# A change to a kernel

A Trainium2 kernel in raw Bass. Each change is traced through the code before it is run; then its result is given, and at the end why.

## The inputs

From the reference program:

~~~python
kernel_name = 'mk_vit_tower_cls_d2_tok_img256_r4_427aee'
~~~

The reference program's inputs, by name, type and shape:

~~~text
x: float32 [4, 3, 64, 64]
cls_tok: float32 [1, 1, 64]
L0_tok_ln1_g: float32 [192]
L0_tok_ln1_b: float32 [192]
L0_tok_W1: float32 [192, 64]
L0_tok_b1: float32 [64]
L0_tok_ln2_g: float32 [64]
L0_tok_ln2_b: float32 [64]
L0_tok_Wp1: float32 [64, 64]
L0_tok_bp1: float32 [64]
L0_tok_lnp_g: float32 [64]
L0_tok_lnp_b: float32 [64]
L0_tok_Wp2: float32 [64, 64]
L0_tok_bp2: float32 [64]
L0_attn_log_lambda_real: float32 [64]
L0_attn_lambda_imag: float32 [64]
L0_attn_log_dt: float32 [64]
L0_attn_B: float32 [64, 64]
L0_attn_C_real: float32 [64, 64]
L0_attn_C_imag: float32 [64, 64]
L0_ffn_Wq_pk: float32 [64, 512]
L0_ffn_pk_keys: float32 [2, 64, 8, 32]
L0_ffn_Wq: float32 [64, 512]
L0_ffn_keys_table: float32 [32768, 64]
L0_ffn_values_table: float32 [32768, 64]
L0_ffn_Wo: float32 [512, 64]
L1_attn_W1: float32 [64, 64]
L1_attn_W2: float32 [64, 64]
L1_attn_bias: float32 [64]
L1_attn_memory_weights: float32 [41, 64]
L1_ffn_Wr: float32 [64, 8]
L1_ffn_br: float32 [8]
L1_ffn_W1: float32 [8, 64, 64]
L1_ffn_b1: float32 [8, 64]
L1_ffn_g1: float32 [8, 64]
L1_ffn_be1: float32 [8, 64]
L1_ffn_m1: float32 [8, 64]
L1_ffn_v1: float32 [8, 64]
L1_ffn_W2: float32 [8, 64, 64]
L1_ffn_b2: float32 [8, 64]
L1_ffn_g2: float32 [8, 64]
L1_ffn_be2: float32 [8, 64]
L1_ffn_m2: float32 [8, 64]
L1_ffn_v2: float32 [8, 64]
L1_ffn_Wo: float32 [8, 64, 64]
L1_ffn_bo: float32 [8, 64]
~~~

## The kernel

This version passes the check below. Parts that the changes do not touch are left out, as marked.

~~~python
from collections import namedtuple
from contextlib import ExitStack
import concourse.bass as bass
from concourse import mybir
ALU = mybir.AluOpType
ACT = mybir.ActivationFunctionType
AX = mybir.AxisListType.X
F32 = mybir.dt.float32
BF16 = mybir.dt.bfloat16
NB = 4
D = 64
SEG = 64
REP = 3
T = 1 + REP * SEG
TOK = NB * SEG
FLAT = NB * (T - 1) + 1
CLS = FLAT - 1
TIMED = NB * T
HALF_F = [(0, 2 * (T - 1)), (2 * (T - 1), FLAT)]
HALF_T = [(0, 2 * T), (2 * T, TIMED)]
PATCH = 192
PC = PATCH // 2
EPS = 1e-5
TOP_LINKS = 13
BN_EPS = 1e-3
H = 8
NK = 64
TOPK = 16
DK = 32
GUARD = 60.0
SLACK = float(2 ** -22)
NEG = -3.0e38
STAIR = [TOPK // (a + 1) for a in range(TOPK)]
NCAND = sum(STAIR)
WIDE = FLAT + FLAT % 2
WH = WIDE // 2
TILE = 128
NTILE = (FLAT - 1) // TILE
JH = 32
CH = 16
GRP = 4
NTG = 2 * CH // GRP
ND, NE, NW = 4, 2, 4
TAPS = 40
PAIRS = (TAPS + 2) // 2
E_ = 8
EP = E_ // 2
C64 = dict(tok_b1=0, ln2_g=1, ln2_b=2, bp1=3, lnp_g=4, lnp_b=5, bp2=6, cls=7, l1_bias=8, m0=9,
           Wp1=10, Wp2=74, BT2=138, W1=266, W2=330, Wr=394, end=402)
C128 = dict(lr=0, li=1, ldt=2, CriT=3, CirT=67, end=131)
CC = dict(ident=0, m0=TILE, m1=2 * TILE, end=2 * TILE + T)
MOE_P = 10
SEMS = """
# ... lines 54 to 56 left out
ssm_exp ssm_n2 ssm_rn ssm_r2 ssm_r ssm_r0 ssm_rinv ssm_ri2 ssm_phase ssm_wc ssm_bx ssm_g ssm_q ssm_q2 ssm_y res_flat
pk_m pk_mc identb_ready sel_ready xst_ready sim_done sims_ready cut_e cut_es s0p_ready zinv_ready
s1h s1r s1m s1p_ready s0q_ready settled tr0_done tr0_read trz_done trz_read tr1_done tr1_read even_ready
b_ready d_ready e_ready w_ready w_used acc_read
tab0 tab1 tab2 tab3 tab4 tab5 tab6 tab7
timed_ready wst_ready kvh_ready q_done q_ready qk_done sc_ready nm_ready p_exp rec_ready p_ready pt_done pt_ready
vw_done vw_ready pv_done res_att
fir_w fir_pad fir_in fir_tot fir_tb fir_tbs fir_done res_fir
bn_sd bn_rec bn_ready
moe_feat moe_log moe_nm moe_le moe_gate moe_gt moe_gts moe_gb moe_gbs moe_h1 moe_a1 moe_h2 moe_a2 moe_w2g moe_y out_ready
out_done
""".split()
Semaphores = namedtuple("Semaphores", SEMS)
LN_SEMS = ("mean", "xc", "sq", "var", "std", "out")
LnSemaphores = namedtuple("LnSemaphores", LN_SEMS)
def tower(nc, xT, tokp, p64, p128, const, sel, pkw, table, wqo, fir, moe, moe_w, out):
    with ExitStack() as ctx:
        def sb(name, shape, dt=F32):
            return ctx.enter_context(nc.sbuf_tensor(name, shape, dt))
        ps = ctx.enter_context(nc.psum_tensor("ps", [128, 8, 512], F32))
        s = Semaphores(*[ctx.enter_context(nc.semaphore(n)) for n in SEMS])
        LN_BASE = dict(ln2=0, lnp=1, lns=2, lnf=3, lna=5, lnm=7)
        ln = LnSemaphores(*[ctx.enter_context(nc.semaphore("ln_" + n)) for n in LN_SEMS])
        kv = sb("kv", [128, H, WIDE])
        zbc = sb("zbc", [128, H, WIDE])
# ... lines 82 to 114 left out
        def col(name, n=1):
            return p64_sb[:, C64[name]:C64[name] + n]
        def par(name, n=1):
            return p128_sb[:, C128[name]:C128[name] + n]
        ident = const_sb[:, CC["ident"]:CC["ident"] + 128]
        mask0 = const_sb[:, CC["m0"]:CC["m0"] + TILE]
        mask1 = const_sb[0:T - TILE, CC["m1"]:CC["m1"] + T]
# ... lines 122 to 155 left out
        d_sb, e_sb, w_sb = ring[:, 0:ND], ring[:, ND:ND + NE], ring[:, ND + NE:ND + NE + NW]
        tab_in = [s.tab0, s.tab1, s.tab2, s.tab3, s.tab4, s.tab5, s.tab6, s.tab7]
        x2t = sb("x2t", [D, TIMED])
        rest = sb("rest", [D, TIMED])
        wqo_sb = sb("wqo_sb", [128, H, D])
        wst = sb("wst", [128, D])
        kvh = sb("kvh", [128, NB, T])
        q_sb = sb("q_sb", [D, NB, T])
        a0 = sb("a0", [TILE, NB, TILE])
        a1 = sb("a1", [T - TILE, NB, T])
        amax = sb("amax", [TILE, 2, NB])
        asum = sb("asum", [TILE, 2, NB])
        arec = sb("arec", [TILE, 2, NB])
        pt0 = sb("pt0", [TILE, NB, TILE])
        pt1 = sb("pt1", [TILE, NB, T - TILE])
        pt2 = sb("pt2", [T - TILE, NB, T - TILE])
        vw0 = sb("vw0", [TILE, NB, D])
        vw1 = sb("vw1", [T - TILE, NB, D])
        def settle(eng):
            eng.sem_inc(s.settled, 1)
# ... lines 176 to 193 left out
        def link(ins):
            nlink[0] += 1
            ins.then_inc(s.dve_chain, 1)
            dve.wait_ge(s.dve_chain, nlink[0])
        def ln_pe(k, src, ready, need, parts, banks):
            for i, (a, b) in enumerate(parts):
                pe.wait_ge(ready, need[i])
                nc.tensor.matmul(ps[0:D, banks[0] + i, 0:b - a], ones64[:], src[:, a:b],
                                 start=True, stop=True).then_inc(ln.mean, 1)
            for i, (a, b) in enumerate(parts):
                pe.wait_ge(ln.sq, LN_BASE[k] + i + 1)
                nc.tensor.matmul(ps[0:D, banks[1] + i, 0:b - a], ones64[:], lnw[:, 1, a:b],
                                 start=True, stop=True).then_inc(ln.var, 1)
        def ln_act(k, parts, banks):
            for i, (a, b) in enumerate(parts):
                act.wait_ge(ln.xc, LN_BASE[k] + i + 1)
                nc.scalar.activation(lnw[:, 1, a:b], lnw[:, 0, a:b], ACT.Square).then_inc(ln.sq, 1)
            for i, (a, b) in enumerate(parts):
                act.wait_ge(ln.var, LN_BASE[k] + i + 1)
                nc.scalar.activation(lnw[:, 2, a:b], ps[0:D, banks[1] + i, 0:b - a], ACT.Sqrt,
                                     bias=eps_sb[0:D, 0:1]).then_inc(ln.std, 1)
        def ln_dve(k, src, dst, parts, banks, affine=None):
            for i, (a, b) in enumerate(parts):
                dve.wait_ge(ln.mean, LN_BASE[k] + i + 1)
                nc.vector.tensor_tensor(lnw[:, 0, a:b], src[:, a:b], ps[0:D, banks[0] + i, 0:b - a],
                                        ALU.subtract).then_inc(ln.xc, 1)
            for i, (a, b) in enumerate(parts):
                dve.wait_ge(ln.std, LN_BASE[k] + i + 1)
                link(nc.vector.reciprocal(lnw[:, 2, a:b], lnw[:, 2, a:b]))
                last = nc.vector.tensor_tensor(dst[:, a:b], lnw[:, 0, a:b], lnw[:, 2, a:b], ALU.mult)
                if affine:
                    link(last)
                    last = nc.vector.tensor_scalar(dst[:, a:b], dst[:, a:b], affine[0], affine[1],
                                                   ALU.mult, ALU.add)
                last.then_inc(ln.out, 1)
# ... lines 229 to 252 left out
        def _(pool):
            n = [0]
            def pl(ins):
                n[0] += 1
                ins.then_inc(s.pool_chain, 1)
                pool.wait_ge(s.pool_chain, n[0])
# ... lines 259 to 264 left out
            def c(k):
                return sp_[:, k:k + 1]
            tt, ts, stt = nc.gpsimd.tensor_tensor, nc.gpsimd.tensor_scalar, nc.gpsimd.scalar_tensor_tensor
            pool.wait_ge(s.in_p128, 16)
            pool.wait_ge(s.ssm_exp, 2)
            pl(ts(c(DT), c(DT), 0.005, 0.1, ALU.max, ALU.min))
            pl(tt(c(AR), c(DT), c(EL), ALU.mult))
# ... lines 272 to 277 left out
            pl(tt(c(N2), c(OM), c(OM), ALU.mult))
            tt(c(N2), c(N2), c(AI2), ALU.add).then_inc(s.ssm_n2, 1)
            pl(tt(c(T1), c(AR2), c(AI2), ALU.add))
            pl(ts(c(T1), c(T1), -1.0, 1.0, ALU.mult, ALU.add))
            pl(tt(c(BRE), c(DT), c(OM), ALU.mult))
            pl(tt(c(BIM), c(DT), c(AI), ALU.mult))
            pool.wait_ge(s.ssm_rn, 1)
            pl(tt(c(ARE), c(T1), c(RN), ALU.mult))
            pl(tt(c(AIM), c(AI), c(RN), ALU.mult))
# ... lines 287 to 290 left out
            pl(tt(c(T1), c(AIM), c(AIM), ALU.mult))
            tt(c(R2), c(R2), c(T1), ALU.add).then_inc(s.ssm_r2, 1)
            pool.wait_ge(s.ssm_rinv, 1)
            pl(tt(c(T1), c(R2), c(RI), ALU.mult))
            pl(tt(c(R), c(R), c(T1), ALU.add))
            ts(c(R), c(R), 0.5, None, ALU.mult).then_inc(s.ssm_r, 1)
            pool.wait_ge(s.ssm_ri2, 1)
            pl(nc.gpsimd.memset(ph[:, 0, 0:1], 1.0))
            pl(nc.gpsimd.memset(ph[:, 1, 0:1], 0.0))
# ... lines 300 to 313 left out
            for lo, a, b, neg in ((0, BRE, BIM, False), (D, BIM, BRE, True)):
# ... lines 315 to 317 left out
                last = tt(pin[q, :], pin[q, :], pin2[q, :], ALU.subtract if neg else ALU.add)
                pl(last) if lo == 0 else last.then_inc(s.ssm_phase, 1)
            pool.wait_ge(s.ssm_phase, 1)
            pl(ts(wcs[0:D, 0, :], p128_sb[0:D, C128["CriT"]:C128["CriT"] + D], 1.0, None, ALU.mult))
            pl(ts(wcs[D:128, 0, :], p128_sb[D:128, C128["CriT"]:C128["CriT"] + D], -1.0, None, ALU.mult))
            ts(wcs[:, 1, :], par("CirT", D), -1.0, None, ALU.mult).then_inc(s.ssm_wc, 1)
            pool.wait_ge(s.ssm_g, NB)
            nc.gpsimd.memset(vq[:, 1, CLS:CLS + 1], 0.0)
            tt(vq[:, 1, 0:CLS].rearrange("p (b t) -> p b t", b=NB), g_sb[:, :, 1:T],
               ph[:, 1, 1:T].unsqueeze(1).broadcast_to([128, NB, T - 1]), ALU.mult).then_inc(s.ssm_q2, 1)
            nc.gpsimd.memset(s0t[:, :, FLAT:WIDE], -1.0)
            nc.gpsimd.memset(s1t[:, :, FLAT:WIDE], 0.0).then_inc(s.even_ready, 1)
            def pieces(u, n, rows):
                pool.wait_ge(s.s1h, n + 1)
                pool.wait_ge(s.s1p_ready, n + 1)
                tt(s1r[0:rows], sim[0:rows, u, H:2 * H].rearrange("p h (j k) -> p (h j) k", j=2),
                   s1p[0:rows, u, :, 0], ALU.subtract).then_inc(s.s1r, 1)
                pool.wait_ge(s.s1m, n + 1)
                tt(s1p[0:rows, u, :, 2], s1r[0:rows], s1p[0:rows, u, :, 1], ALU.subtract).then_inc(s.s1p_ready, 1)
                pool.wait_ge(s.s0p_ready, n + 1)
                tt(s0p[0:rows, u, :, 1], sim[0:rows, u, 0:H], cut[0:rows, 2].unsqueeze(2).broadcast_to([rows, H, NK]),
                   ALU.subtract).then_inc(s.s0q_ready, 1)
            pool.sem_inc(s.s1p_ready, 1)
            with pool.Fori(0, NTILE // 2) as i:
                for u in range(2):
                    pieces(u, 2 * i + u, TILE)
            pieces(0, NTILE, 1)
            pool.wait_ge(s.bn_rec, 1)
            prm = moe_sb[:].rearrange("p a (l k) -> p a l k", l=2)
            pl(tt(bn[:, 0], prm[:, :, :, 1], bn[:, 0], ALU.mult))
            pl(tt(bn[:, 2], prm[:, :, :, 0], prm[:, :, :, 3], ALU.subtract))
            pl(tt(bn[:, 2], bn[:, 2], bn[:, 0], ALU.mult))
            tt(bn[:, 1], bn[:, 2], prm[:, :, :, 2], ALU.add).then_inc(s.bn_ready, 1)
            pool.wait_ge(s.in_fir, 16)
            pool.wait_ge(s.w_used, NW + H * 2 * CH)
            nc.gpsimd.memset(xpad[:, :, 0:TAPS + 1], 0.0)
            pl(ts(firm, fir_sb[:, 0:PAIRS], fir_sb[:, PAIRS:PAIRS + 1], None, ALU.subtract))
# ... lines 355 to 359 left out
        def _(act_):
# ... lines 361 to 365 left out
            act.wait_ge(s.in_p128, 16)
            nc.scalar.activation(sp_[:, 0:1], par("lr"), ACT.Exp).then_inc(s.ssm_exp, 1)
            nc.scalar.activation(sp_[:, 1:2], par("ldt"), ACT.Exp).then_inc(s.ssm_exp, 1)
            act.wait_ge(s.tok_var, 1)
            nc.scalar.activation(tk[:, 2, 0], ps[0:PC, 1, 0:TOK], ACT.Sqrt, bias=eps_sb[0:PC, 0:1]).then_inc(s.tok_std, 1)
            act.wait_ge(s.in_p64, 16)
            act.wait_ge(s.tok_z, 1)
            nc.scalar.activation(tz[:, 0], ps[0:D, 2, 0:TOK], ACT.Identity, bias=col("tok_b1")).then_inc(s.tok_zb, 1)
            nc.scalar.copy(u_sb[:, TOK:TOK + 1], col("cls")).then_inc(s.cls_ready, 1)
            act.wait_ge(s.ssm_r2, 1)
            nc.scalar.activation(sp_[:, 13:14], sp_[:, 12:13], ACT.Sqrt).then_inc(s.ssm_r0, 1)
# ... lines 377 to 380 left out
            act.wait_ge(ln.out, LN_BASE["lnp"] + 1)
            nc.scalar.activation(tz[:, 4], tz[:, 3], ACT.Exp, scale=-1.0).then_inc(s.silu_e, 1)
            act.wait_ge(s.tok_o, 1)
            nc.scalar.activation(u_sb[:, 0:TOK], ps[0:D, 0, 0:TOK], ACT.Identity, bias=col("bp2")).then_inc(s.tok_ready, 1)
            ln_act("lns", [(0, TOK + 1)], (1, 2))
            act.wait_ge(s.in_sel, 16)
            nc.scalar.copy(sel_sb[:], sel_in).then_inc(s.sel_ready, 1)
            act.wait_ge(s.in_moe, 16)
            nc.scalar.activation(bn[:, 3], moe_sb[:].rearrange("p a (l k) -> p a l k", l=2)[:, :, :, 4], ACT.Sqrt,
                                 bias=eps_sb[:, 1:2]).then_inc(s.bn_sd, 1)
            act.wait_ge(s.in_const, 16)
            nc.scalar.copy(identb[:], ident).then_inc(s.identb_ready, 1)
            mv = m_sb[:].rearrange("p (g q k) -> p g q k", g=4, q=4)
            for q in range(4):
# ... lines 395 to 397 left out
            ln_act("lnf", HALF_F, (3, 5))
            def stage_tile(u, lo, rows):
                nc.scalar.copy(xst[:, u, 0:rows], x2[:, lo]).then_inc(s.xst_ready, 1)
            def scores_out(u, n, rows):
                act.wait_ge(s.sim_done, n + 1)
                for k in range(2):
                    nc.scalar.copy(sim[0:rows, u, 8 * k:8 * k + 8], ps[0:rows, k, :].rearrange("p (h k) -> p h k", k=NK)
                                   ).then_inc(s.sims_ready, 1)
                act.wait_ge(s.sims_ready, 2 * n + 2)
                nc.scalar.copy(s1p[0:rows, u, :, 0], sim[0:rows, u, H:2 * H].rearrange("p h (j k) -> p (h j) k", j=2)
                               ).then_inc(s.s1h, 1)
                act.wait_ge(s.s1r, n + 1)
                nc.scalar.copy(s1p[0:rows, u, :, 1], s1r[0:rows]).then_inc(s.s1m, 1)
            def turned_out(n, lo, rows):
                act.wait_ge(s.cut_e, n + 1)
                nc.scalar.activation(ez[0:rows, 1], ez[0:rows, 0], ACT.Exp).then_inc(s.cut_es, 1)
                act.wait_ge(s.tr0_done, n + 1)
                nc.scalar.copy(s0t[:, :, lo], ps[:, 2:4, :].rearrange("p a (h k) -> p (a h) k", h=4)[:, :, 0:rows]
                               ).then_inc(s.tr0_read, 1)
                act.wait_ge(s.tr1_done, n + 1)
                nc.scalar.copy(s1t[:, :, lo], ps[0:3 * JH, 6:8, :].bitcast(BF16).rearrange("p a (h k) -> p (a h) k", h=8)[:, :, 0:rows]
                               ).then_inc(s.tr1_read, 1)
                act.wait_ge(s.trz_done, n + 1)
                nc.scalar.copy(zbc[:, :, lo], ps[:, 4:6, :].rearrange("p a (h k) -> p (a h) k", h=4)[:, :, 0:rows]
                               ).then_inc(s.trz_read, 1)
            act.wait_ge(ln.out, LN_BASE["lnf"] + 2)
            stage_tile(0, slice(0, TILE), TILE)
# ... lines 425 to 433 left out
            scores_out(1, n + 1, TILE)
            turned_out(n, slice(n * TILE, n * TILE + TILE), TILE)
            stage_tile(0, slice(CLS, FLAT), 1)
            scores_out(0, NTILE, 1)
            turned_out(n + 1, slice(n * TILE + TILE, CLS), TILE)
            turned_out(NTILE, slice(CLS, FLAT), 1)
            with act.Fori(0, H) as h:
                for c in range(2 * CH):
                    act.wait_ge(s.d_ready, h * 2 * CH + c + 1)
                    nc.scalar.activation(e_sb[:, c % NE], d_sb[:, c % ND], ACT.Exp).then_inc(s.e_ready, 1)
                act.wait_ge(s.w_used, NW + (h + 1) * 2 * CH)
                nc.scalar.copy(kv[:, bass.ds(h, 1), :].rearrange("p o (a n) -> p (o a) n", a=2),
                               ps[:, 4:6, 0:WH]).then_inc(s.acc_read, 1)
            act.wait_ge(s.in_wqo, 16)
            act.sem_inc(s.vw_done, 1)
            with act.Fori(0, H) as h:
                act.wait_ge(s.vw_done, h + 1)
                nc.scalar.copy(wst[:].unsqueeze(1), wqo_sb[:, bass.ds(h, 1), :]).then_inc(s.wst_ready, 1)
                act.wait_ge(s.q_done, h + 1)
                nc.scalar.mul(q_sb[:].rearrange("p b t -> p (b t)").rearrange("p (a n) -> p a n", a=2),
                              ps[0:D, 0:2, 0:2 * T], float(D) ** -0.5).then_inc(s.q_ready, 1)
                act.wait_ge(s.nm_ready, h + 1)
                for b in range(NB):
                    nc.scalar.activation(a0[:, b], a0[:, b], ACT.Exp, bias=amax[:, 0, b:b + 1],
                                         accum_out=asum[:, 0, b:b + 1])
                    last = nc.scalar.activation(a1[:, b], a1[:, b], ACT.Exp, bias=amax[0:T - TILE, 1, b:b + 1],
                                                accum_out=asum[0:T - TILE, 1, b:b + 1])
                last.then_inc(s.p_exp, 1)
                act.wait_ge(s.pt_done, h + 1)
                nc.scalar.copy(pt0[:], ps[:, 5, :].rearrange("p (b i) -> p b i", b=NB))
                nc.scalar.copy(pt1[:], ps[:, 6, 0:NB * (T - TILE)].rearrange("p (b i) -> p b i", b=NB))
                nc.scalar.copy(pt2[:], ps[0:T - TILE, 7, 0:NB * (T - TILE)].rearrange("p (b i) -> p b i", b=NB)
                               ).then_inc(s.pt_ready, 1)
            ln_act("lna", HALF_T, (2, 4))
            act.wait_ge(s.fir_w, 1)
            for a in range(2):
                act.wait_ge(ln.out, LN_BASE["lna"] + a + 1)
                nc.scalar.copy(xpad[0:D, 2 * a:2 * a + 2, TAPS:TAPS + T],
                               xl[:, 2 * a * T:(2 * a + 2) * T].rearrange("p (b t) -> p b t", b=2)).then_inc(s.fir_in, 1)
            act.wait_ge(s.fir_tb, 1)
# ... lines 474 to 481 left out
            for p in range(EP):
# ... lines 483 to 489 left out
                if p == 0:
                    act.wait_ge(s.moe_gt, 1)
                    nc.scalar.copy(gt[:], ps[0:E_, 7, 0:T]).then_inc(s.moe_gts, 1)
                    act.wait_ge(s.moe_gb, 1)
                    nc.scalar.copy(gb.rearrange("p (c a) t -> p c (a t)", c=2), ps[:, 6:8, 0:2 * T]).then_inc(s.moe_gbs, 1)
        @block.vector
        def _(dve_):
# ... lines 497 to 507 left out
            for c in range(2):
                nc.vector.tensor_scalar(tk[:, 3, c], tk[:, 3, c], tokp_sb[:, c:c + 1], tokp_sb[:, 2 + c:3 + c],
                                        ALU.mult, ALU.add).then_inc(s.tok_xn, 1)
            dve.wait_ge(s.ssm_n2, 1)
            nc.vector.reciprocal(sp_[:, 8:9], sp_[:, 7:8]).then_inc(s.ssm_rn, 1)
            dve.wait_ge(s.in_p64, 16)
            ln_dve("ln2", tz[:, 0], tz[:, 1], [(0, TOK)], (3, 4), (col("ln2_g"), col("ln2_b")))
            dve.wait_ge(s.ssm_r0, 1)
            link(nc.vector.tensor_scalar(sp_[:, 20:21], sp_[:, 13:14], 1e-30, None, ALU.max))
            nc.vector.reciprocal(sp_[:, 14:15], sp_[:, 20:21]).then_inc(s.ssm_rinv, 1)
            ln_dve("lnp", tz[:, 2], tz[:, 3], [(0, TOK)], (6, 7), (col("lnp_g"), col("lnp_b")))
            dve.wait_ge(s.ssm_r, 1)
            link(nc.vector.tensor_scalar(sp_[:, 20:21], sp_[:, 13:14], 1e-30, None, ALU.max))
            nc.vector.reciprocal(sp_[:, 14:15], sp_[:, 20:21]).then_inc(s.ssm_ri2, 1)
            dve.wait_ge(s.silu_e, 1)
            link(nc.vector.tensor_scalar(tz[:, 4], tz[:, 4], 1.0, None, ALU.add))
# ... lines 524 to 564 left out
            def shaped(ap):
                return ap.rearrange("p (b t) -> p b t", b=NB)
# ... lines 567 to 571 left out
            def best_tile(u, n, rows):
                k = [0]
                sm, tp = sim[0:rows, u], top[0:rows]
                def lk(ins):
                    k[0] += 1
                    ins.then_inc(s.top_chain, 1)
                    dve.wait_ge(s.top_chain, n * TOP_LINKS + k[0])
                    settle(dve)
# ... lines 580 to 629 left out
                lk(nc.vector.reduce_sum(cut[0:rows, 0], ez[0:rows, 1], AX))
                nc.vector.reciprocal(zinv[0:rows, u], cut[0:rows, 0]).then_inc(s.zinv_ready, 1)
                assert k[0] == TOP_LINKS
            with dve.Fori(0, NTILE // 2) as i:
# ... lines 634 to 637 left out
            dve.wait_ge(s.even_ready, 1)
            dve.wait_ge(s.tr0_read, NTILE + 2)
            def add(h, c):
                dve.wait_ge(s.b_ready, h * 2 * CH + c + 1)
                nc.vector.tensor_tensor(d_sb[:, c % ND].rearrange("p (a n) -> p a n", a=2),
                                        ps[:, 2 * (c % 2):2 * (c % 2) + 2, 0:WH],
                                        s0t[:, bass.ds(h, 1), :].rearrange("p o (a n) -> p (o a) n", a=2),
                                        ALU.add).then_inc(s.d_ready, 1)
            def weigh(h, c):
                dve.wait_ge(s.e_ready, h * 2 * CH + c + 1)
                dve.wait_ge(s.w_used, h * 2 * CH + c + 1)
                nc.vector.scalar_tensor_tensor(w_sb[:, c % NW], d_sb[:, c % ND], 0.0, e_sb[:, c % NE],
                                               ALU.is_ge, ALU.mult).then_inc(s.w_ready, 1)
            def head(h, last):
                for c in range(2 * CH):
                    if c < 2 * CH - 1:
                        add(h, c + 1)
                    elif not last:
                        add(h + 1, 0)
                    weigh(h, c)
            add(0, 0)
            with dve.Fori(0, H - 1) as h:
                head(h, False)
            head(H - 1, True)
            with dve.Fori(0, H) as h:
                dve.wait_ge(s.acc_read, h + 2)
                dve.wait_ge(s.trz_read, NTILE + 2)
                kh, zh = kv[:, bass.ds(h, 1), :], zbc[:, bass.ds(h, 1), :]
                nc.vector.tensor_tensor(kvh[:, :, 1:T], kh[:, :, 0:CLS].rearrange("p o (b t) -> p (o b) t", b=NB),
                                        zh[:, :, 0:CLS].rearrange("p o (b t) -> p (o b) t", b=NB), ALU.mult)
                nc.vector.tensor_tensor(kvh[:, :, 0:1], kh[:, :, CLS:FLAT].broadcast_to([128, NB, 1]),
                                        zh[:, :, CLS:FLAT].broadcast_to([128, NB, 1]), ALU.mult).then_inc(s.kvh_ready, 1)
                dve.wait_ge(s.qk_done, h + 1)
                nc.vector.tensor_tensor(a0[:], ps[:, 2, :].rearrange("p (b j) -> p b j", b=NB),
                                        mask0.unsqueeze(1).broadcast_to([TILE, NB, TILE]), ALU.add)
                n1 = T - TILE
                nc.vector.tensor_tensor(a1[:].rearrange("p (a b) j -> p a b j", a=2),
                                        ps[0:n1, 3:5, 0:2 * T].rearrange("p a (b j) -> p a b j", b=2),
                                        mask1.unsqueeze(1).unsqueeze(1).broadcast_to([n1, 2, 2, T]),
                                        ALU.add).then_inc(s.sc_ready, 1)
                dve.wait_ge(s.sc_ready, h + 1)
                nc.vector.tensor_reduce(amax[:, 0], a0[:], AX, ALU.max, negate=True)
                nc.vector.tensor_reduce(amax[0:n1, 1], a1[:], AX, ALU.max, negate=True).then_inc(s.nm_ready, 1)
                dve.wait_ge(s.p_exp, h + 1)
                nc.vector.reciprocal(arec[:, 0], asum[:, 0])
                nc.vector.reciprocal(arec[0:n1, 1], asum[0:n1, 1]).then_inc(s.rec_ready, 1)
                dve.wait_ge(s.rec_ready, h + 1)
                nc.vector.tensor_tensor(a0[:], a0[:], arec[:, 0].unsqueeze(2).broadcast_to([TILE, NB, TILE]), ALU.mult)
                nc.vector.tensor_tensor(a1[:], a1[:], arec[0:n1, 1].unsqueeze(2).broadcast_to([n1, NB, T]),
                                        ALU.mult).then_inc(s.p_ready, 1)
                dve.wait_ge(s.vw_done, h + 2)
                nc.vector.tensor_copy(vw0[:], ps[:, 2, 0:NB * D].rearrange("p (b e) -> p b e", b=NB))
                nc.vector.tensor_copy(vw1[:], ps[0:n1, 3, 0:NB * D].rearrange("p (b e) -> p b e", b=NB)
                                      ).then_inc(s.vw_ready, 1)
                dve.wait_ge(s.pv_done, h + 1)
                rv = rest[:].rearrange("p (a n) -> p a n", a=2)
                nc.vector.tensor_tensor(rv, rv, ps[0:D, 0:2, 0:2 * T], ALU.add).then_inc(s.res_att, 1)
            ln_dve("lna", rest, xl, HALF_T, (2, 4))
            dve.wait_ge(s.fir_w, 1)
            for a in range(2):
                dve.wait_ge(ln.out, LN_BASE["lna"] + a + 1)
                nc.vector.tensor_copy(xpad[D:128, 2 * a:2 * a + 2, TAPS + 1:TAPS + T],
                                      xl[:, 2 * a * T:(2 * a + 2) * T].rearrange("p (b t) -> p b t", b=2)[:, :, 0:T - 1]
                                      ).then_inc(s.fir_pad, 1)
            link(nc.vector.reduce_sum(tot[:, 0], shaped(xl), AX))
            nc.vector.tensor_scalar(tot[:, 1], tot[:, 0], col("m0"), None, ALU.mult).then_inc(s.fir_tot, 1)
            dve.wait_ge(s.fir_tbs, 1)
            for b in range(NB):
# ... lines 706 to 708 left out
                nc.vector.scalar_tensor_tensor(r, ps[0:D, b // 2, (b % 2) * T:(b % 2 + 1) * T], tot[:, 2, b:b + 1], r,
                                               ALU.add, ALU.add).then_inc(s.res_fir, 1)
            ln_dve("lnm", rest, xl, HALF_T, (2, 4))
            dve.wait_ge(ln.out, LN_BASE["lnm"] + 2)
            nc.vector.reduce_sum(feat[:], shaped(xl).rearrange("p b t -> p t b"), AX).then_inc(s.moe_feat, 1)
            dve.wait_ge(s.moe_log, 1)
            for f, rows in ((0, TILE), (1, T - TILE)):
# ... lines 716 to 733 left out
        def _(pe_):
# ... lines 735 to 764 left out
            for i, (a, b) in enumerate(HALF_F):
                mm(ps[0:D, 1 + i, 0:b - a], wcs[:, 0, :], vq[:, 0, a:b], start=True, stop=False)
                mm(ps[0:D, 1 + i, 0:b - a], wcs[:, 1, :], vq[:, 1, a:b], start=False, stop=True).then_inc(s.ssm_y, 1)
            pe.wait_ge(s.in_keys, 16)
            pe.wait_ge(s.silu_out, 1)
# ... lines 770 to 777 left out
            ln_pe("lnf", res, s.res_flat, [1, 2], HALF_F, (3, 5))
            def scores(u, n, rows):
                pe.wait_ge(s.xst_ready, n + 1)
                pe.wait_ge(s.sims_ready, 2 * n)
                for k in range(2):
                    last = mm(ps[0:rows, k, :], xst[:, u, 0:rows], m_sb[:, 512 * k:512 * k + 512], start=True, stop=True)
                last.then_inc(s.sim_done, 1)
            def turn(u, n, rows):
# ... lines 786 to 799 left out
                pe.wait_ge(s.zinv_ready, n + 1)
                pe.wait_ge(s.trz_read, n + 1)
                for h in range(H):
                    last = mm(ps[:, 4 + h // 4, (h % 4) * 128:(h % 4) * 128 + rows],
# ... lines 804 to 820 left out
            pe.wait_ge(s.even_ready, 1)
            pe.wait_ge(s.trz_read, NTILE + 2)
            def spread(h, c, free):
                if free:
                    pe.wait_ge(s.d_ready, h * 2 * CH + c - 1)
                for a in range(2):
                    last = mm(ps[:, 2 * (c % 2) + a, 0:WH], sel_sb[:, c % CH],
                              s1t[:, bass.ds(2 * h + c // CH, 1), a * WH:(a + 1) * WH], start=True, stop=True)
                last.then_inc(s.b_ready, 1)
            def gather(h, c):
                if c == 0:
                    pe.wait_ge(s.acc_read, h + 1)
                if c % GRP == 0:
                    pe.wait_ge(tab_in[c // GRP], 16 * (h + 1))
                pe.wait_ge(s.w_ready, h * 2 * CH + c + 1)
                for a in range(2):
                    last = mm(ps[:, 4 + a, 0:WH], tab_sb[:, c // GRP, c % GRP], w_sb[:, c % NW, a * WH:(a + 1) * WH],
                              start=(c == 0), stop=(c == 2 * CH - 1))
                last.then_inc(s.w_used, 1)
            def pe_head(h, last):
                for c in range(2 * CH):
                    if c < 2 * CH - 3:
                        spread(h, c + 3, True)
                    elif not last:
                        spread(h + 1, c - (2 * CH - 3), True)
                    gather(h, c)
            pe.sem_inc(s.acc_read, 1)
            spread(0, 0, False)
            spread(0, 1, False)
            spread(0, 2, True)
            with pe.Fori(0, H - 1) as h:
                pe_head(h, False)
            pe_head(H - 1, True)
            n1 = T - TILE
            pe.wait_ge(s.timed_ready, 2)
            pe.sem_inc(s.res_att, 1)
            with pe.Fori(0, H) as h:
                pe.wait_ge(s.wst_ready, h + 1)
                pe.wait_ge(s.res_att, h + 1)
                settle(pe)
                for a, (lo, hi) in enumerate(HALF_T):
                    last = mm(ps[0:D, a, 0:2 * T], wst[0:D], x2t[:, lo:hi], start=True, stop=True)
                last.then_inc(s.q_done, 1)
                pe.wait_ge(s.q_ready, h + 1)
                pe.wait_ge(s.kvh_ready, h + 1)
                for b in range(NB):
                    mm(ps[:, 2, b * TILE:(b + 1) * TILE], q_sb[:, b, 0:TILE], kvh[0:D, b, 0:TILE], start=True, stop=True)
                for b in range(NB):
                    last = mm(ps[0:n1, 3 + b // 2, (b % 2) * T:(b % 2) * T + T], q_sb[:, b, TILE:T], kvh[0:D, b],
                              start=True, stop=True)
                last.then_inc(s.qk_done, 1)
                pe.wait_ge(s.sc_ready, h + 1)
                for b in range(NB):
                    mm(ps[:, 2, b * D:(b + 1) * D], kvh[D:128, b, 0:TILE], wst[D:128], start=True, stop=True)
                for b in range(NB):
                    last = mm(ps[0:n1, 3, b * D:(b + 1) * D], kvh[D:128, b, TILE:T], wst[D:128], start=True, stop=True)
                last.then_inc(s.vw_done, 1)
                pe.wait_ge(s.p_ready, h + 1)
                for b in range(NB):
                    nc.tensor.transpose(ps[:, 5, b * TILE:(b + 1) * TILE], a0[:, b], ident)
                    nc.tensor.transpose(ps[:, 6, b * n1:(b + 1) * n1], a1[:, b, 0:TILE], ident[0:n1, 0:n1])
                    last = nc.tensor.transpose(ps[0:n1, 7, b * n1:(b + 1) * n1], a1[:, b, TILE:T], ident[0:n1, 0:n1])
                last.then_inc(s.pt_done, 1)
                pe.wait_ge(s.pt_ready, h + 1)
                pe.wait_ge(s.vw_ready, h + 1)
                settle(pe)
                for b in range(NB):
                    y = ps[0:D, b // 2, (b % 2) * T:(b % 2) * T + T]
                    mm(y[:, 0:TILE], vw0[:, b], pt0[:, b], start=True, stop=True)
                    mm(y[:, TILE:T], vw0[:, b], pt1[:, b], start=True, stop=False)
                    last = mm(y[:, TILE:T], vw1[:, b], pt2[:, b], start=False, stop=True)
                last.then_inc(s.pv_done, 1)
            ln_pe("lna", rest, s.res_att, [H + 1, H + 1], HALF_T, (2, 4))
            pe.wait_ge(s.fir_w, 1)
            for a in range(2):
                pe.wait_ge(s.fir_in, a + 1)
                pe.wait_ge(s.fir_pad, a + 1)
                for k in range(PAIRS):
                    last = mm(ps[0:D, a, 0:2 * T], firw[:, k], xpad[:, 2 * a:2 * a + 2, TAPS - 2 * k:TAPS - 2 * k + T],
# ... lines 900 to 907 left out
            def layer1(p):
                if p:
                    pe.wait_ge(s.moe_a1, p)
                for a, (lo, hi) in enumerate(HALF_T):
                    last = mm(ps[:, a, 0:2 * T], w1m[:, p * 128:(p + 1) * 128], xl[:, lo:hi], start=True, stop=True)
                last.then_inc(s.moe_h1, 1)
# ... lines 914 to 945 left out
def layouts(inp):
# ... lines 947 to 951 left out
    two = lambda v: v.reshape(2, PC, -1).transpose(1, 0, 2).reshape(PC, -1)
    a["tokp"] = np.concatenate([two(f["L0_tok_ln1_g"]), two(f["L0_tok_ln1_b"]), two(f["L0_tok_W1"])], axis=1)
    c1 = lambda v: v.reshape(D, 1)
    BT = f["L0_attn_B"].T
# ... lines 956 to 983 left out
    both = lambda v: np.concatenate([v, v])
# ... lines 985 to 1002 left out
def kernel(**inputs):
# ... lines 1004 to 1009 left out
    for name, a in layouts(inputs).items():
        arrays[f"in_{name}"] = a
        args[name] = nc.dram_tensor(f"in_{name}", a.shape, _mybir.dt.from_np(a.dtype), kind="ExternalInput").ap()
    out = nc.dram_tensor("out", (D, TIMED), F32, kind="ExternalOutput").ap()
# ... lines 1014 to 1017 left out
~~~

## The check

Each version is built for the chip and then run in the instruction-level simulator with its race detector on. The run must end, and the outputs must be finite and agree with the reference within bounds. A version can fail by a data race, a semaphore race, a deadlock, NaN or inf, wrong values, a read of memory that it has not written, or a refusal by the build. The simulator fills memory that was never written with NaN and refuses most reads of bytes that still belong to an earlier tile. The race detector takes semaphore waits and drains, with what follows from them, as order. Queue order serves between TensorE's matmuls and transposes, except in the row-tile case below; on another engine it does not order a compute instruction's write after an earlier compute instruction's read, whatever the distance. It also counts as data races, when nothing orders them, two engines on one PSUM bank and 32-partition quadrant, reads included; two matmuls from different row tiles of one tiling mode into one bank and quadrant; and two Pool instructions in which different Q7 cores both read or both write the same 16 partitions, the cores being counted from each operand's start partition. A wait on an engine's compute instruction covers its earlier compute instructions. Most reads of SBUF or PSUM bytes last written under another tensor's name are refused, padding included.

## Change 1, to the kernel above

~~~diff
--- before.py
+++ after.py
@@ -41,6 +41,10 @@
 GRP = 4
 NTG = 2 * CH // GRP
 ND, NE, NW = 4, 2, 4
+HALF_CH = CH
+Q_AT, QK_AT, PT_AT, Y_AT = 0, 2, 10, 12
+QS_AT, VW_AT, EXP_AT, PTS_AT = 2, 5, 7, 12
+MASK_AT, REC_AT, RES_AT = 4, 8, 14
 TAPS = 40
 PAIRS = (TAPS + 2) // 2
 E_ = 8
@@ -60,7 +64,7 @@
 b_ready d_ready e_ready w_ready w_used acc_read
 tab0 tab1 tab2 tab3 tab4 tab5 tab6 tab7
 timed_ready wst_ready kvh_ready q_done q_ready qk_done sc_ready nm_ready p_exp rec_ready p_ready pt_done pt_ready
-vw_done vw_ready pv_done res_att
+vw_ready pv_done res_att
 fir_w fir_pad fir_in fir_tot fir_tb fir_tbs fir_done res_fir
 bn_sd bn_rec bn_ready
 moe_feat moe_log moe_nm moe_le moe_gate moe_gt moe_gts moe_gb moe_gbs moe_h1 moe_a1 moe_h2 moe_a2 moe_w2g moe_y out_ready
@@ -342,6 +346,20 @@
                 for u in range(2):
                     pieces(u, 2 * i + u, TILE)
             pieces(0, NTILE, 1)
+            with pool.Fori(0, H) as h:
+                pool.wait_ge(s.acc_read, h + 2)
+                pool.wait_ge(s.qk_done, 2 * h + 1)
+                kh, zh = kv[:, bass.ds(h, 1), :], zbc[:, bass.ds(h, 1), :]
+                tt(kvh[:, :, 1:T], kh[:, :, 0:CLS].rearrange("p o (b t) -> p (o b) t", b=NB),
+                   zh[:, :, 0:CLS].rearrange("p o (b t) -> p (o b) t", b=NB), ALU.mult)
+                tt(kvh[:, :, 0:1], kh[:, :, CLS:FLAT].broadcast_to([128, NB, 1]),
+                   zh[:, :, CLS:FLAT].broadcast_to([128, NB, 1]), ALU.mult).then_inc(s.kvh_ready, 1)
+                for a in range(2):
+                    b2 = slice(2 * a, 2 * a + 2)
+                    pool.wait_ge(s.rec_ready, 2 * h + a + 1)
+                    tt(a0[:, b2], a0[:, b2], arec[:, 0, b2].unsqueeze(2).broadcast_to([TILE, 2, TILE]), ALU.mult)
+                    tt(a1[:, b2], a1[:, b2], arec[0:T - TILE, 1, b2].unsqueeze(2).broadcast_to([T - TILE, 2, T]),
+                       ALU.mult).then_inc(s.p_ready, 1)
             pool.wait_ge(s.bn_rec, 1)
             prm = moe_sb[:].rearrange("p a (l k) -> p a l k", l=2)
             pl(tt(bn[:, 0], prm[:, :, :, 1], bn[:, 0], ALU.mult))
@@ -437,33 +455,60 @@
             scores_out(0, NTILE, 1)
             turned_out(n + 1, slice(n * TILE + TILE, CLS), TILE)
             turned_out(NTILE, slice(CLS, FLAT), 1)
-            with act.Fori(0, H) as h:
-                for c in range(2 * CH):
-                    act.wait_ge(s.d_ready, h * 2 * CH + c + 1)
-                    nc.scalar.activation(e_sb[:, c % NE], d_sb[:, c % ND], ACT.Exp).then_inc(s.e_ready, 1)
-                act.wait_ge(s.w_used, NW + (h + 1) * 2 * CH)
-                nc.scalar.copy(kv[:, bass.ds(h, 1), :].rearrange("p o (a n) -> p (o a) n", a=2),
-                               ps[:, 4:6, 0:WH]).then_inc(s.acc_read, 1)
-            act.wait_ge(s.in_wqo, 16)
-            act.sem_inc(s.vw_done, 1)
-            with act.Fori(0, H) as h:
-                act.wait_ge(s.vw_done, h + 1)
+            def head_weights(h):
+                act.wait_ge(s.qk_done, 2 * h + 1)
                 nc.scalar.copy(wst[:].unsqueeze(1), wqo_sb[:, bass.ds(h, 1), :]).then_inc(s.wst_ready, 1)
-                act.wait_ge(s.q_done, h + 1)
-                nc.scalar.mul(q_sb[:].rearrange("p b t -> p (b t)").rearrange("p (a n) -> p a n", a=2),
-                              ps[0:D, 0:2, 0:2 * T], float(D) ** -0.5).then_inc(s.q_ready, 1)
-                act.wait_ge(s.nm_ready, h + 1)
-                for b in range(NB):
+            def queries_out(h, a):
+                act.wait_ge(s.q_done, 2 * h + a + 1)
+                nc.scalar.mul(q_sb[:, 2 * a:2 * a + 2].rearrange("p b t -> p (b t)"), ps[0:D, 6, 0:2 * T],
+                              float(D) ** -0.5).then_inc(s.q_ready, 1)
+            def values_out(h, a):
+                act.wait_ge(s.qk_done, 2 * h + a + 2)
+                nc.scalar.copy(vw0[:, 2 * a:2 * a + 2], ps[:, 6, 2 * TILE:2 * TILE + 2 * D].rearrange("p (b e) -> p b e", b=2))
+                nc.scalar.copy(vw1[:, 2 * a:2 * a + 2],
+                               ps[0:T - TILE, 6, 2 * TILE + 2 * D:2 * TILE + 4 * D].rearrange("p (b e) -> p b e", b=2)
+                               ).then_inc(s.vw_ready, 1)
+            def prob_exps(h, a):
+                act.wait_ge(s.nm_ready, 2 * h + a + 1)
+                for b in range(2 * a, 2 * a + 2):
                     nc.scalar.activation(a0[:, b], a0[:, b], ACT.Exp, bias=amax[:, 0, b:b + 1],
                                          accum_out=asum[:, 0, b:b + 1])
                     last = nc.scalar.activation(a1[:, b], a1[:, b], ACT.Exp, bias=amax[0:T - TILE, 1, b:b + 1],
                                                 accum_out=asum[0:T - TILE, 1, b:b + 1])
                 last.then_inc(s.p_exp, 1)
-                act.wait_ge(s.pt_done, h + 1)
-                nc.scalar.copy(pt0[:], ps[:, 5, :].rearrange("p (b i) -> p b i", b=NB))
-                nc.scalar.copy(pt1[:], ps[:, 6, 0:NB * (T - TILE)].rearrange("p (b i) -> p b i", b=NB))
-                nc.scalar.copy(pt2[:], ps[0:T - TILE, 7, 0:NB * (T - TILE)].rearrange("p (b i) -> p b i", b=NB)
+            def probs_out(h, a):
+                n1, b2 = T - TILE, slice(2 * a, 2 * a + 2)
+                act.wait_ge(s.pt_done, 2 * h + a + 1)
+                nc.scalar.copy(pt0[:, b2], ps[:, 6, 0:2 * TILE].rearrange("p (b i) -> p b i", b=2))
+                nc.scalar.copy(pt1[:, b2], ps[:, 6, 2 * TILE:2 * T].rearrange("p (b i) -> p b i", b=2))
+                nc.scalar.copy(pt2[:, b2], ps[0:n1, 7, 0:2 * n1].rearrange("p (b i) -> p b i", b=2)
                                ).then_inc(s.pt_ready, 1)
+            def attend(h, c):
+                a, k = c // HALF_CH, c % HALF_CH
+                if c == 0:
+                    head_weights(h)
+                for at, step in ((QS_AT, queries_out), (VW_AT, values_out), (EXP_AT, prob_exps), (PTS_AT, probs_out)):
+                    if k == at:
+                        step(h, a)
+            def sums_out(h):
+                act.wait_ge(s.w_used, NW + (h + 1) * 2 * CH)
+                nc.scalar.copy(kv[:, bass.ds(h, 1), :].rearrange("p o (a n) -> p (o a) n", a=2),
+                               ps[:, 4:6, 0:WH]).then_inc(s.acc_read, 1)
+            def exps(h, before):
+                for c in range(2 * CH):
+                    act.wait_ge(s.d_ready, h * 2 * CH + c + 1)
+                    nc.scalar.activation(e_sb[:, c % NE], d_sb[:, c % ND], ACT.Exp).then_inc(s.e_ready, 1)
+                    if before is not None:
+                        if c == 1:
+                            sums_out(before)
+                        attend(before, c)
+            act.wait_ge(s.in_wqo, 16)
+            exps(0, None)
+            with act.Fori(0, H - 1) as i:
+                exps(i + 1, i)
+            sums_out(H - 1)
+            for c in range(2 * CH):
+                attend(H - 1, c)
             ln_act("lna", HALF_T, (2, 4))
             act.wait_ge(s.fir_w, 1)
             for a in range(2):
@@ -648,50 +693,45 @@
                 dve.wait_ge(s.w_used, h * 2 * CH + c + 1)
                 nc.vector.scalar_tensor_tensor(w_sb[:, c % NW], d_sb[:, c % ND], 0.0, e_sb[:, c % NE],
                                                ALU.is_ge, ALU.mult).then_inc(s.w_ready, 1)
-            def head(h, last):
+            def mask_scores(h, a):
+                n1, b2 = T - TILE, slice(2 * a, 2 * a + 2)
+                dve.wait_ge(s.qk_done, 2 * h + a + 2)
+                nc.vector.tensor_tensor(a0[:, b2], ps[:, 6, 0:2 * TILE].rearrange("p (b j) -> p b j", b=2),
+                                        mask0.unsqueeze(1).broadcast_to([TILE, 2, TILE]), ALU.add)
+                nc.vector.tensor_tensor(a1[:, b2], ps[0:n1, 7, 0:2 * T].rearrange("p (b j) -> p b j", b=2),
+                                        mask1.unsqueeze(1).broadcast_to([n1, 2, T]), ALU.add).then_inc(s.sc_ready, 1)
+                dve.wait_ge(s.sc_ready, 2 * h + a + 1)
+                nc.vector.tensor_reduce(amax[:, 0, b2], a0[:, b2], AX, ALU.max, negate=True)
+                nc.vector.tensor_reduce(amax[0:n1, 1, b2], a1[:, b2], AX, ALU.max, negate=True).then_inc(s.nm_ready, 1)
+            def invert_sums(h, a):
+                n1, b2 = T - TILE, slice(2 * a, 2 * a + 2)
+                dve.wait_ge(s.p_exp, 2 * h + a + 1)
+                nc.vector.reciprocal(arec[:, 0, b2], asum[:, 0, b2])
+                nc.vector.reciprocal(arec[0:n1, 1, b2], asum[0:n1, 1, b2]).then_inc(s.rec_ready, 1)
+            def to_residual(h, a):
+                lo, hi = HALF_T[a]
+                dve.wait_ge(s.pv_done, 2 * h + a + 1)
+                nc.vector.tensor_tensor(rest[:, lo:hi], rest[:, lo:hi], ps[0:D, 7, 0:2 * T], ALU.add).then_inc(s.res_att, 1)
+            def attend(h, c):
+                for at, step in ((MASK_AT, mask_scores), (REC_AT, invert_sums), (RES_AT, to_residual)):
+                    if c % HALF_CH == at:
+                        step(h, c // HALF_CH)
+            def head(h, before, last):
                 for c in range(2 * CH):
                     if c < 2 * CH - 1:
                         add(h, c + 1)
                     elif not last:
                         add(h + 1, 0)
                     weigh(h, c)
+                    if before is not None:
+                        attend(before, c)
             add(0, 0)
-            with dve.Fori(0, H - 1) as h:
-                head(h, False)
-            head(H - 1, True)
-            with dve.Fori(0, H) as h:
-                dve.wait_ge(s.acc_read, h + 2)
-                dve.wait_ge(s.trz_read, NTILE + 2)
-                kh, zh = kv[:, bass.ds(h, 1), :], zbc[:, bass.ds(h, 1), :]
-                nc.vector.tensor_tensor(kvh[:, :, 1:T], kh[:, :, 0:CLS].rearrange("p o (b t) -> p (o b) t", b=NB),
-                                        zh[:, :, 0:CLS].rearrange("p o (b t) -> p (o b) t", b=NB), ALU.mult)
-                nc.vector.tensor_tensor(kvh[:, :, 0:1], kh[:, :, CLS:FLAT].broadcast_to([128, NB, 1]),
-                                        zh[:, :, CLS:FLAT].broadcast_to([128, NB, 1]), ALU.mult).then_inc(s.kvh_ready, 1)
-                dve.wait_ge(s.qk_done, h + 1)
-                nc.vector.tensor_tensor(a0[:], ps[:, 2, :].rearrange("p (b j) -> p b j", b=NB),
-                                        mask0.unsqueeze(1).broadcast_to([TILE, NB, TILE]), ALU.add)
-                n1 = T - TILE
-                nc.vector.tensor_tensor(a1[:].rearrange("p (a b) j -> p a b j", a=2),
-                                        ps[0:n1, 3:5, 0:2 * T].rearrange("p a (b j) -> p a b j", b=2),
-                                        mask1.unsqueeze(1).unsqueeze(1).broadcast_to([n1, 2, 2, T]),
-                                        ALU.add).then_inc(s.sc_ready, 1)
-                dve.wait_ge(s.sc_ready, h + 1)
-                nc.vector.tensor_reduce(amax[:, 0], a0[:], AX, ALU.max, negate=True)
-                nc.vector.tensor_reduce(amax[0:n1, 1], a1[:], AX, ALU.max, negate=True).then_inc(s.nm_ready, 1)
-                dve.wait_ge(s.p_exp, h + 1)
-                nc.vector.reciprocal(arec[:, 0], asum[:, 0])
-                nc.vector.reciprocal(arec[0:n1, 1], asum[0:n1, 1]).then_inc(s.rec_ready, 1)
-                dve.wait_ge(s.rec_ready, h + 1)
-                nc.vector.tensor_tensor(a0[:], a0[:], arec[:, 0].unsqueeze(2).broadcast_to([TILE, NB, TILE]), ALU.mult)
-                nc.vector.tensor_tensor(a1[:], a1[:], arec[0:n1, 1].unsqueeze(2).broadcast_to([n1, NB, T]),
-                                        ALU.mult).then_inc(s.p_ready, 1)
-                dve.wait_ge(s.vw_done, h + 2)
-                nc.vector.tensor_copy(vw0[:], ps[:, 2, 0:NB * D].rearrange("p (b e) -> p b e", b=NB))
-                nc.vector.tensor_copy(vw1[:], ps[0:n1, 3, 0:NB * D].rearrange("p (b e) -> p b e", b=NB)
-                                      ).then_inc(s.vw_ready, 1)
-                dve.wait_ge(s.pv_done, h + 1)
-                rv = rest[:].rearrange("p (a n) -> p a n", a=2)
-                nc.vector.tensor_tensor(rv, rv, ps[0:D, 0:2, 0:2 * T], ALU.add).then_inc(s.res_att, 1)
+            head(0, None, False)
+            with dve.Fori(0, H - 2) as i:
+                head(i + 1, i, False)
+            head(H - 1, H - 2, True)
+            for c in range(2 * CH):
+                attend(H - 1, c)
             ln_dve("lna", rest, xl, HALF_T, (2, 4))
             dve.wait_ge(s.fir_w, 1)
             for a in range(2):
@@ -837,60 +877,74 @@
                     last = mm(ps[:, 4 + a, 0:WH], tab_sb[:, c // GRP, c % GRP], w_sb[:, c % NW, a * WH:(a + 1) * WH],
                               start=(c == 0), stop=(c == 2 * CH - 1))
                 last.then_inc(s.w_used, 1)
-            def pe_head(h, last):
+            n1 = T - TILE
+            def queries(h, a):
+                if a == 0:
+                    pe.wait_ge(s.wst_ready, h + 1)
+                    settle(pe)
+                lo, hi = HALF_T[a]
+                mm(ps[0:D, 6, 0:2 * T], wst[0:D], x2t[:, lo:hi], start=True, stop=True).then_inc(s.q_done, 1)
+            def scores_values(h, a):
+                pe.wait_ge(s.q_ready, 2 * h + a + 1)
+                pe.wait_ge(s.res_att, 2 * h + a + 1)
+                if a == 0:
+                    pe.wait_ge(s.kvh_ready, h + 1)
+                for b in range(2):
+                    mm(ps[:, 6, b * TILE:(b + 1) * TILE], q_sb[:, 2 * a + b, 0:TILE], kvh[0:D, 2 * a + b, 0:TILE],
+                       start=True, stop=True)
+                for b in range(2):
+                    mm(ps[0:n1, 7, b * T:(b + 1) * T], q_sb[:, 2 * a + b, TILE:T], kvh[0:D, 2 * a + b], start=True, stop=True)
+                for b in range(2):
+                    at = 2 * TILE + b * D
+                    mm(ps[:, 6, at:at + D], kvh[D:128, 2 * a + b, 0:TILE], wst[D:128], start=True, stop=True)
+                    last = mm(ps[0:n1, 6, at + 2 * D:at + 3 * D], kvh[D:128, 2 * a + b, TILE:T], wst[D:128],
+                              start=True, stop=True)
+                last.then_inc(s.qk_done, 1)
+            def turn_probs(h, a):
+                pe.wait_ge(s.vw_ready, 2 * h + a + 1)
+                pe.wait_ge(s.p_ready, 2 * h + a + 1)
+                for b in range(2):
+                    at = 2 * TILE + b * n1
+                    nc.tensor.transpose(ps[:, 6, b * TILE:(b + 1) * TILE], a0[:, 2 * a + b], ident)
+                    nc.tensor.transpose(ps[:, 6, at:at + n1], a1[:, 2 * a + b, 0:TILE], ident[0:n1, 0:n1])
+                    last = nc.tensor.transpose(ps[0:n1, 7, b * n1:(b + 1) * n1], a1[:, 2 * a + b, TILE:T], ident[0:n1, 0:n1])
+                last.then_inc(s.pt_done, 1)
+            def output(h, a):
+                pe.wait_ge(s.pt_ready, 2 * h + a + 1)
+                settle(pe)
+                for b in range(2):
+                    y = ps[0:D, 7, b * T:(b + 1) * T]
+                    mm(y[:, 0:TILE], vw0[:, 2 * a + b], pt0[:, 2 * a + b], start=True, stop=True)
+                    mm(y[:, TILE:T], vw0[:, 2 * a + b], pt1[:, 2 * a + b], start=True, stop=False)
+                    last = mm(y[:, TILE:T], vw1[:, 2 * a + b], pt2[:, 2 * a + b], start=False, stop=True)
+                last.then_inc(s.pv_done, 1)
+            def attend(h, c):
+                for at, step in ((Q_AT, queries), (QK_AT, scores_values), (PT_AT, turn_probs), (Y_AT, output)):
+                    if c % HALF_CH == at:
+                        step(h, c // HALF_CH)
+            def pe_head(h, before, last):
                 for c in range(2 * CH):
                     if c < 2 * CH - 3:
                         spread(h, c + 3, True)
                     elif not last:
                         spread(h + 1, c - (2 * CH - 3), True)
                     gather(h, c)
+                    if before is not None:
+                        attend(before, c)
+            pe.wait_ge(s.timed_ready, 2)
             pe.sem_inc(s.acc_read, 1)
+            pe.sem_inc(s.res_att, 1)
+            pe.sem_inc(s.qk_done, 1)
             spread(0, 0, False)
             spread(0, 1, False)
             spread(0, 2, True)
-            with pe.Fori(0, H - 1) as h:
-                pe_head(h, False)
-            pe_head(H - 1, True)
-            n1 = T - TILE
-            pe.wait_ge(s.timed_ready, 2)
-            pe.sem_inc(s.res_att, 1)
-            with pe.Fori(0, H) as h:
-                pe.wait_ge(s.wst_ready, h + 1)
-                pe.wait_ge(s.res_att, h + 1)
-                settle(pe)
-                for a, (lo, hi) in enumerate(HALF_T):
-                    last = mm(ps[0:D, a, 0:2 * T], wst[0:D], x2t[:, lo:hi], start=True, stop=True)
-                last.then_inc(s.q_done, 1)
-                pe.wait_ge(s.q_ready, h + 1)
-                pe.wait_ge(s.kvh_ready, h + 1)
-                for b in range(NB):
-                    mm(ps[:, 2, b * TILE:(b + 1) * TILE], q_sb[:, b, 0:TILE], kvh[0:D, b, 0:TILE], start=True, stop=True)
-                for b in range(NB):
-                    last = mm(ps[0:n1, 3 + b // 2, (b % 2) * T:(b % 2) * T + T], q_sb[:, b, TILE:T], kvh[0:D, b],
-                              start=True, stop=True)
-                last.then_inc(s.qk_done, 1)
-                pe.wait_ge(s.sc_ready, h + 1)
-                for b in range(NB):
-                    mm(ps[:, 2, b * D:(b + 1) * D], kvh[D:128, b, 0:TILE], wst[D:128], start=True, stop=True)
-                for b in range(NB):
-                    last = mm(ps[0:n1, 3, b * D:(b + 1) * D], kvh[D:128, b, TILE:T], wst[D:128], start=True, stop=True)
-                last.then_inc(s.vw_done, 1)
-                pe.wait_ge(s.p_ready, h + 1)
-                for b in range(NB):
-                    nc.tensor.transpose(ps[:, 5, b * TILE:(b + 1) * TILE], a0[:, b], ident)
-                    nc.tensor.transpose(ps[:, 6, b * n1:(b + 1) * n1], a1[:, b, 0:TILE], ident[0:n1, 0:n1])
-                    last = nc.tensor.transpose(ps[0:n1, 7, b * n1:(b + 1) * n1], a1[:, b, TILE:T], ident[0:n1, 0:n1])
-                last.then_inc(s.pt_done, 1)
-                pe.wait_ge(s.pt_ready, h + 1)
-                pe.wait_ge(s.vw_ready, h + 1)
-                settle(pe)
-                for b in range(NB):
-                    y = ps[0:D, b // 2, (b % 2) * T:(b % 2) * T + T]
-                    mm(y[:, 0:TILE], vw0[:, b], pt0[:, b], start=True, stop=True)
-                    mm(y[:, TILE:T], vw0[:, b], pt1[:, b], start=True, stop=False)
-                    last = mm(y[:, TILE:T], vw1[:, b], pt2[:, b], start=False, stop=True)
-                last.then_inc(s.pv_done, 1)
-            ln_pe("lna", rest, s.res_att, [H + 1, H + 1], HALF_T, (2, 4))
+            pe_head(0, None, False)
+            with pe.Fori(0, H - 2) as i:
+                pe_head(i + 1, i, False)
+            pe_head(H - 1, H - 2, True)
+            for c in range(2 * CH):
+                attend(H - 1, c)
+            ln_pe("lna", rest, s.res_att, [2 * H, 2 * H + 1], HALF_T, (2, 4))
             pe.wait_ge(s.fir_w, 1)
             for a in range(2):
                 pe.wait_ge(s.fir_in, a + 1)
~~~

### Trace

1. Hunks in order.
- Constants: HALF_CH = 16; PE steps at k = 0, 2, 10, 12; ACT at 2, 5, 7, 12; DVE at 4, 8, 14.
- SEMS: `vw_done` removed.
- Pool: new loop builds `kvh` and scales `a0`, `a1` per half; uses acc_read, qk_done, rec_ready, kvh_ready, p_ready.
- ACT: attention split into steps on banks 6 and 7, placed among the next head's exps; `sums_out` moved to c = 1; ACT now writes `vw0`, `vw1`.
- DVE: `mask_scores`, `invert_sums`, `to_residual` on banks 6 and 7, interleaved; the wait on trz_read goes.
- PE: `queries`, `scores_values`, `turn_probs`, `output` on banks 6 and 7; the waits on sc_ready and the res_att wait before the query matmul go; qk_done seeded with 1; "lna" waits become [16, 17].

2. Counts. Shapes: T = 193, n1 = 65, 2T = 386. With the seed, qk_done stands at 2h + a + 2 after `scores_values(h, a)`: 2, 3 for head 0, 16, 17 for head 7. `mask_scores` and `values_out` wait for exactly that value. `head_weights(h)` and the pool wait for 2h + 1, which is the last wst and kvh read of head h − 1, so those overwrites are ordered. res_att reaches 2h + a + 2 after `to_residual(h, a)`, so 16 and 17 at the end, matching the "lna" waits per half.

3. Can the interleaving block? Head h + 1 running, before = h. ACT at c = 0 runs `head_weights(h)`; PE after `gather(h+1, 0)` needs wst_ready, but `gather(h+1, 0)` first waits acc_read ≥ h + 2, which ACT gives at c = 1 after exp(h+1, 1). That exp needs add(h+1, 1), which needs spread(h+1, 1), issued in the previous pe_head at c = 30; spread(h+1, 3) before the gather needs d_ready ≥ 32(h+1) + 2, the same add. `sums_out(h)` waits w_used ≥ 4 + 32(h+1), all gathers of head h, already issued. DVE issues add(h+1, 1) before weigh(h+1, 0). The cycle does not close. At c = 2 ACT's `queries_out` needs q_done from PE c = 0, and PE's QK at c = 2 follows gather 2, needing only exp 2, issued before `queries_out`. At k = 12 ACT needs pt_done from PE k = 10, PE's `output` needs pt_ready from ACT k = 12, and DVE k = 14 needs pv_done. Apart from PE's acc_read wait at c = 0, every wait points back to an earlier or equal step, so no hang shows.

4. Bank 6 across engines, one half. `queries(h, 0)` writes ps[0:64, 6] after wst_ready; ACT's wst copy follows `probs_out(h−1, 1)` on ACT, and a wait on an engine's compute instruction covers its earlier compute instructions. `queries(h, 1)` has no wait of its own but follows `output(h, 0)`'s wait on pt_ready, which covers ACT's reads; DVE's read was covered through p_ready. `scores_values` waits q_ready before writing bank 6 and res_att ≥ 2h + a + 1 before bank 7, that is the previous `to_residual`. Those orders hold.

5. After `scores_values`, two engines read bank 6: DVE `ps[:, 6, 0:2 * TILE]` in `mask_scores` (c = 4) and ACT `ps[:, 6, 2 * TILE:2 * TILE + 2 * D]` in `values_out` (c = 5). Both wait the same qk_done value. Are they unordered readers of one bank and quadrant? The Trainium skill, PSUM — Partial Sum Buffer, counts a ScalarE read against a VectorE read as a collision even at disjoint columns. In the interleaved heads ACT runs exp(h+1, 5) first, needing d_ready from add(h+1, 5), which DVE issues at c = 4 before `mask_scores`: that gives no order. `values_out` sits right after exp 5, so nothing puts it after `mask_scores`. Conversely DVE at c = 4 has waited only e_ready for exp 4. No wait links the two reads; this is a bank conflict, first at head 0, half 0, if nothing earlier fires.

6. Inside `scores_values` itself, for h = 0, a = 0. First loop: `mm(ps[:, 6, b * TILE:(b + 1) * TILE], q_sb[...], kvh[0:D, ...])`, operands on partitions 0–63, K = 64, output all 128 partitions. Third loop: `mm(ps[:, 6, at:at + D], kvh[D:128, ...], wst[D:128])`, operands on partitions 64–127, K = 64, output 128 partitions, columns 256 onward. The row tile follows the operands' start partition, by the Trainium skill, TensorE: Matmul & The Clock Gate, so these are row tiles 0 and 64 of the same 64 × 128 mode, into bank 6, quadrants 0–3. Only the bank-7 matmuls lie between; no wait or drain does. The old code had `pe.wait_ge(s.sc_ready, h + 1)` between the same two groups, which followed from qk_done; that wait went with the removed block. Queue order does not serve across row tiles of one tiling mode that write one bank and quadrant, so this is a race on every schedule, and it occurs before qk_done rises, ahead of step 5.

7. Pool operands and neighbours. All operands are SBUF, legal for GpSimd. The two `kvh` writes start at partition 0, so each core keeps its own 16 partitions; `a0` and `a1` likewise start at 0. The zbc read lost its trz_read wait, but PE waits `s.trz_read, NTILE + 2` before its gathers, and acc_read ≥ h + 2 follows from w_used. Partitions 65–127 of `arec[:, 1]` are not read. `kv[h]` is written by `sums_out(h)` before acc_read reaches h + 2.

8. Rewrites of `a0`, `a1`, `amax`, `asum`, `arec` for the same half one head later follow qk_done, which comes after PE's transposes and their waits on p_ready. `vw0`, `vw1`, `pt0`–`pt2` are rewritten after qk_done or pt_done of the next head; PE had waited res_att for the preceding half, which follows pv_done. Column ranges fit: values end at 256 + 256 = 512, transposes at 256 + 130 = 386. In `output`, the start=True groups in bank 7 finish per b before the next begins, so the written bits give the right sums.

9. The lines that increment timed_ready and the body of `turn` are left out; the moved wait on timed_ready is not judged. `turned_out` last reads banks 6:8 before the trz_read copy on ACT, which PE waits for.

10. Weighing: counts agree, no hang was found, and operands are legal. Two races stand. The row-tile pair into bank 6 in `scores_values(0, 0)` is certain on every schedule and comes first; the DVE and ACT reads of bank 6 would follow. The forecast is a data race at PSUM bank 6.

Verdict before the run: it fails with a data race (chance of passing: 4 in 100).

### Result

The version failed with a data race.

~~~text
PsumBankConflict: PSUM bank conflict (core 0): PE WRITE(ps) and the earlier PE WRITE(ps) both use PSUM bank 6, partitions 0-31, and nothing orders them: the earlier instruction is PE instruction #426 and engine PE is only synchronized with PE instructions through #416. PSUM collision: two Tensor Engine matmuls from different row tiles (stationary operands at SBUF partitions 0 and 64, tiling mode 64x128) write the same PSUM bank quadrant (partitions 0-127 and 0-127) without ordering. The PE array runs different row tiles of one tiling mode concurrently; on trn2 this is NRT error 1004 (PSUM_COLLISION) at 4 or more fp32 columns per matmul and silently wrong sums at 1-2 columns.
Prior Instruction I-2787 :  PE Matmult out=[dt.float32@ps_set+3200:[[4096, 128], [1, 128]]] in=[dt.float32@kvh_set+193:[[772, 64], [1, 128]], dt.float32@q_sb_set+193:[[772, 64], [1, 128]]] start_tensor_calc=True stop_tensor_calc=True tile_size=(64, 128) tile_position=(0, 0) 
Current Instruction I-2790 :  PE Matmult out=[dt.float32@ps_set+3328:[[4096, 128], [1, 64]]] in=[dt.float32@wst_set+4096:[[64, 64], [1, 64]], dt.float32@kvh_set+49408:[[772, 64], [1, 128]]] start_tensor_calc=True stop_tensor_calc=True tile_size=(64, 128) tile_position=(64, 0) 
Prior Instruction Traceback:
  File 
~~~

## Trying a fix

Step 6 found it: prior output ps+3200 is bank 6 column 128, the query-key product of b = 1; current ps+3328 is column 256, the first value product, in row tile 64. PE needs a completion wait between them. Step 5's DVE and ACT reads of bank 6 need ordering too.

~~~diff
--- before.py
+++ after.py
@@ -65,5 +65,5 @@
 tab0 tab1 tab2 tab3 tab4 tab5 tab6 tab7
 timed_ready wst_ready kvh_ready q_done q_ready qk_done sc_ready nm_ready p_exp rec_ready p_ready pt_done pt_ready
-vw_ready pv_done res_att
+vw_ready pv_done res_att qk_mid
 fir_w fir_pad fir_in fir_tot fir_tb fir_tbs fir_done res_fir
 bn_sd bn_rec bn_ready
@@ -464,5 +464,5 @@
                               float(D) ** -0.5).then_inc(s.q_ready, 1)
             def values_out(h, a):
-                act.wait_ge(s.qk_done, 2 * h + a + 2)
+                act.wait_ge(s.sc_ready, 2 * h + a + 1)
                 nc.scalar.copy(vw0[:, 2 * a:2 * a + 2], ps[:, 6, 2 * TILE:2 * TILE + 2 * D].rearrange("p (b e) -> p b e", b=2))
                 nc.scalar.copy(vw1[:, 2 * a:2 * a + 2],
@@ -894,5 +894,8 @@
                        start=True, stop=True)
                 for b in range(2):
-                    mm(ps[0:n1, 7, b * T:(b + 1) * T], q_sb[:, 2 * a + b, TILE:T], kvh[0:D, 2 * a + b], start=True, stop=True)
+                    last = mm(ps[0:n1, 7, b * T:(b + 1) * T], q_sb[:, 2 * a + b, TILE:T], kvh[0:D, 2 * a + b],
+                              start=True, stop=True)
+                last.then_inc(s.qk_mid, 1)
+                pe.wait_ge(s.qk_mid, 2 * h + a + 1)
                 for b in range(2):
                     at = 2 * TILE + b * D
~~~

PE now waits for both query-key groups of a half before starting row tile 64; the new count is 2h + a + 1, 16 at the end. ACT reads the values only after sc_ready, which covers DVE's bank 6 read and, through it, qk_done. ACT's wait at k = 5 depends on DVE's k = 4 and PE's k = 2, so no cycle appears. The remaining risk is a hidden conflict in the many interleaved steps or left-out lines. Chance of passing: 84 in 100.

The patched version passed the check.

The run confirms that the patched version passes this check; it was not run on a chip. The self-wait on `qk_mid` cures the row-tile race. It also holds the value matmuls behind the score matmuls into bank 7, which the bank rule does not require, since the value matmuls write only bank 6. `values_out` now waits for `sc_ready`, so the ACT read of bank 6 can no longer overlap the DVE read. No run tested that hunk alone, nor showed the race it addresses.

## Why change 1 failed

Different row tiles of one tiling mode may not write one PSUM bank and quadrant unordered: the message and the Trainium skill, PSUM — Partial Sum Buffer, give the same rule. Before the change, `pe.wait_ge(s.sc_ready, h + 1)` kept the score and value groups apart in banks 2 and 3.

On a chip, that skill page reports error 1004 for such writes at four or more fp32 columns when they overlap; these write 128 and 64 columns (not run on hardware).

The trace in hindsight. Step 6 decided it, and it holds. The race of step 5, DVE against ACT on bank 6, was not shown by a run, since the check stopped earlier; the patched version orders those reads. Step 6 rested on `mm`, whose definition is left out; the message's `tile_position` values confirm it.

To carry over. When matmuls are merged or moved into one PSUM bank, compare the start partitions of their operands. Matmuls from different row tiles of one tiling mode that write one bank and quadrant need a semaphore wait or a drain between them, so list the waits that the removed block had there.
